# Three-part bf16 split of the resident tables by reading upper halves of fp32 words, with its buffers and semaphores, and new positions for the one-hot builds in the vector engine's round

A Trainium2 kernel in raw Bass, reviewed for correctness before it was run.

## The reference

~~~python
import numpy as np
import jax
import jax.numpy as jnp
def _softmax(x, axis=-1):
    return jax.nn.softmax(x, axis=axis)
def _gelu(x):
    return jax.nn.gelu(x, approximate=True)
def _silu(x):
    return jax.nn.silu(x)
def _sigmoid(x):
    return jax.nn.sigmoid(x)
def _layernorm(x, axis=-1, eps=1e-05):
    m = jnp.mean(x, axis=axis, keepdims=True)
    v = jnp.var(x, axis=axis, keepdims=True)
    return (x - m) / jnp.sqrt(v + eps)
def _scatter_add(tgt, idx, src, axis=0):
    return tgt.at[idx].add(src)
def _segment_sum(src, seg, n):
    return jax.ops.segment_sum(src, seg, n)
kernel_name = 'mk_dlrm_tower_d1_rec_r8_10e807'
def setup_inputs(seed: int=0):
    np.random.seed(seed)
    _w = jnp.asarray
    def _rec_inputs():
        import jax
        import jax.numpy as jnp
        _tk = jax.random.key(seed)
        ids = jnp.stack([jax.random.randint(jax.random.fold_in(_tk, 200 + f), (2048,), 0, v, jnp.int32) for f, v in enumerate([1000, 1250, 1250, 125000, 12500, 12500, 1250, 1000, 12500, 1250, 1250, 1250, 1250, 1250, 12500, 1000, 1000, 1250, 1250, 1250, 12500, 1000, 1250, 1250, 12500, 1000])], axis=1)
        tbl_0 = 0.05 * jax.random.normal(jax.random.fold_in(_tk, 500 + 0), (1000, 128), jnp.float32)
        tbl_1 = 0.05 * jax.random.normal(jax.random.fold_in(_tk, 500 + 1), (1250, 128), jnp.float32)
        tbl_2 = 0.05 * jax.random.normal(jax.random.fold_in(_tk, 500 + 2), (1250, 128), jnp.float32)
        tbl_3 = 0.05 * jax.random.normal(jax.random.fold_in(_tk, 500 + 3), (125000, 128), jnp.float32)
        tbl_4 = 0.05 * jax.random.normal(jax.random.fold_in(_tk, 500 + 4), (12500, 128), jnp.float32)
        tbl_5 = 0.05 * jax.random.normal(jax.random.fold_in(_tk, 500 + 5), (12500, 128), jnp.float32)
        tbl_6 = 0.05 * jax.random.normal(jax.random.fold_in(_tk, 500 + 6), (1250, 128), jnp.float32)
        tbl_7 = 0.05 * jax.random.normal(jax.random.fold_in(_tk, 500 + 7), (1000, 128), jnp.float32)
        tbl_8 = 0.05 * jax.random.normal(jax.random.fold_in(_tk, 500 + 8), (12500, 128), jnp.float32)
        tbl_9 = 0.05 * jax.random.normal(jax.random.fold_in(_tk, 500 + 9), (1250, 128), jnp.float32)
        tbl_10 = 0.05 * jax.random.normal(jax.random.fold_in(_tk, 500 + 10), (1250, 128), jnp.float32)
        tbl_11 = 0.05 * jax.random.normal(jax.random.fold_in(_tk, 500 + 11), (1250, 128), jnp.float32)
        tbl_12 = 0.05 * jax.random.normal(jax.random.fold_in(_tk, 500 + 12), (1250, 128), jnp.float32)
        tbl_13 = 0.05 * jax.random.normal(jax.random.fold_in(_tk, 500 + 13), (1250, 128), jnp.float32)
        tbl_14 = 0.05 * jax.random.normal(jax.random.fold_in(_tk, 500 + 14), (12500, 128), jnp.float32)
        tbl_15 = 0.05 * jax.random.normal(jax.random.fold_in(_tk, 500 + 15), (1000, 128), jnp.float32)
        tbl_16 = 0.05 * jax.random.normal(jax.random.fold_in(_tk, 500 + 16), (1000, 128), jnp.float32)
        tbl_17 = 0.05 * jax.random.normal(jax.random.fold_in(_tk, 500 + 17), (1250, 128), jnp.float32)
        tbl_18 = 0.05 * jax.random.normal(jax.random.fold_in(_tk, 500 + 18), (1250, 128), jnp.float32)
        tbl_19 = 0.05 * jax.random.normal(jax.random.fold_in(_tk, 500 + 19), (1250, 128), jnp.float32)
        tbl_20 = 0.05 * jax.random.normal(jax.random.fold_in(_tk, 500 + 20), (12500, 128), jnp.float32)
        tbl_21 = 0.05 * jax.random.normal(jax.random.fold_in(_tk, 500 + 21), (1000, 128), jnp.float32)
        tbl_22 = 0.05 * jax.random.normal(jax.random.fold_in(_tk, 500 + 22), (1250, 128), jnp.float32)
        tbl_23 = 0.05 * jax.random.normal(jax.random.fold_in(_tk, 500 + 23), (1250, 128), jnp.float32)
        tbl_24 = 0.05 * jax.random.normal(jax.random.fold_in(_tk, 500 + 24), (12500, 128), jnp.float32)
        tbl_25 = 0.05 * jax.random.normal(jax.random.fold_in(_tk, 500 + 25), (1000, 128), jnp.float32)
        _rk = jax.random.fold_in(_tk, 7)
        r_dense_features = -0.000520686 + 1.00062 * jax.random.normal(jax.random.fold_in(_rk, 101), (2048, 128), jnp.float32)
        W_top1 = 0.0405887 * jax.random.normal(jax.random.fold_in(_tk, 801), (607, 512), jnp.float32)
        W_top2 = 0.0441942 * jax.random.normal(jax.random.fold_in(_tk, 802), (512, 256), jnp.float32)
        W_top3 = 0.0625 * jax.random.normal(jax.random.fold_in(_tk, 803), (256, 1), jnp.float32)
        b_top1 = jnp.zeros((512,), jnp.float32)
        b_top2 = jnp.zeros((256,), jnp.float32)
        return (r_dense_features, ids, tbl_0, tbl_1, tbl_2, tbl_3, tbl_4, tbl_5, tbl_6, tbl_7, tbl_8, tbl_9, tbl_10, tbl_11, tbl_12, tbl_13, tbl_14, tbl_15, tbl_16, tbl_17, tbl_18, tbl_19, tbl_20, tbl_21, tbl_22, tbl_23, tbl_24, tbl_25, W_top1, b_top1, W_top2, b_top2, W_top3)
    r_dense_features, ids, tbl_0, tbl_1, tbl_2, tbl_3, tbl_4, tbl_5, tbl_6, tbl_7, tbl_8, tbl_9, tbl_10, tbl_11, tbl_12, tbl_13, tbl_14, tbl_15, tbl_16, tbl_17, tbl_18, tbl_19, tbl_20, tbl_21, tbl_22, tbl_23, tbl_24, tbl_25, W_top1, b_top1, W_top2, b_top2, W_top3 = _rec_inputs()
    def _L0_rec_setup():
        import jax, jax.numpy as jnp
        import numpy as np
        B, F, D = (2048, 26, 128)
        key = jax.random.key(seed)
        k1, k2 = jax.random.split(key)
        dense_features = jax.random.normal(k1, (B, D), dtype=jnp.float32)
        sparse_values = jax.random.normal(k2, (B, F, D), dtype=jnp.float32)
        return {'dense_features': dense_features, 'sparse_values': sparse_values}
    _L0_rec_all = _L0_rec_setup()
    _L0_rec_in = {k: v for k, v in _L0_rec_all.items() if k in ()}
    del _L0_rec_all
    return {'r_dense_features': r_dense_features, 'ids': ids, 'tbl_0': tbl_0, 'tbl_1': tbl_1, 'tbl_2': tbl_2, 'tbl_3': tbl_3, 'tbl_4': tbl_4, 'tbl_5': tbl_5, 'tbl_6': tbl_6, 'tbl_7': tbl_7, 'tbl_8': tbl_8, 'tbl_9': tbl_9, 'tbl_10': tbl_10, 'tbl_11': tbl_11, 'tbl_12': tbl_12, 'tbl_13': tbl_13, 'tbl_14': tbl_14, 'tbl_15': tbl_15, 'tbl_16': tbl_16, 'tbl_17': tbl_17, 'tbl_18': tbl_18, 'tbl_19': tbl_19, 'tbl_20': tbl_20, 'tbl_21': tbl_21, 'tbl_22': tbl_22, 'tbl_23': tbl_23, 'tbl_24': tbl_24, 'tbl_25': tbl_25, 'W_top1': W_top1, 'b_top1': b_top1, 'W_top2': W_top2, 'b_top2': b_top2, 'W_top3': W_top3}
def reference(r_dense_features, ids, tbl_0, tbl_1, tbl_2, tbl_3, tbl_4, tbl_5, tbl_6, tbl_7, tbl_8, tbl_9, tbl_10, tbl_11, tbl_12, tbl_13, tbl_14, tbl_15, tbl_16, tbl_17, tbl_18, tbl_19, tbl_20, tbl_21, tbl_22, tbl_23, tbl_24, tbl_25, W_top1, b_top1, W_top2, b_top2, W_top3):
    import jax
    import jax.numpy as jnp
    def _L0_rec_ref(dense_features, sparse_values):
        import jax, jax.numpy as jnp
        import numpy as np
        B, F, D = (2048, 26, 128)
        sd = jnp.einsum('bfd,bd->bf', sparse_values, dense_features)
        ss = jnp.einsum('bfd,bgd->bfg', sparse_values, sparse_values)
        iu, ju = jnp.triu_indices(F, k=1)
        pairs = ss[:, iu, ju]
        return jnp.concatenate([dense_features, sd, pairs], axis=1)
    e = jnp.stack([tbl_0[ids[:, 0]], tbl_1[ids[:, 1]], tbl_2[ids[:, 2]], tbl_3[ids[:, 3]], tbl_4[ids[:, 4]], tbl_5[ids[:, 5]], tbl_6[ids[:, 6]], tbl_7[ids[:, 7]], tbl_8[ids[:, 8]], tbl_9[ids[:, 9]], tbl_10[ids[:, 10]], tbl_11[ids[:, 11]], tbl_12[ids[:, 12]], tbl_13[ids[:, 13]], tbl_14[ids[:, 14]], tbl_15[ids[:, 15]], tbl_16[ids[:, 16]], tbl_17[ids[:, 17]], tbl_18[ids[:, 18]], tbl_19[ids[:, 19]], tbl_20[ids[:, 20]], tbl_21[ids[:, 21]], tbl_22[ids[:, 22]], tbl_23[ids[:, 23]], tbl_24[ids[:, 24]], tbl_25[ids[:, 25]]], axis=1)
    z = _L0_rec_ref(r_dense_features, e)
    z = z.reshape(z.shape[0], -1)
    h = jnp.concatenate([z, r_dense_features], axis=1)
    h = jnp.maximum(h @ W_top1 + b_top1, 0.0)
    h = jnp.maximum(h @ W_top2 + b_top2, 0.0)
    y = h @ W_top3
    return y
_drawn_inputs = setup_inputs
def setup_inputs(seed=0):
    import zlib
    import numpy as np
    out = dict(_drawn_inputs(seed))
    spreads = {'b_top1': (0.0, 0.1), 'b_top2': (0.0, 0.1)}
    factors = {}
    for name, (base, spread) in spreads.items():
        noise = np.random.default_rng([zlib.crc32(name.encode()), seed]).standard_normal(out[name].shape)
        drawn = base * np.exp(spread * noise) if base else spread * noise
        out[name] = jnp.asarray(drawn.astype(out[name].dtype))
    for name, factor in factors.items():
        out[name] = (out[name] * factor).astype(out[name].dtype)
    return out
~~~

## The kernel before

This version passed the check below.

~~~python
import concourse.bass as bass
from concourse import mybir
from contextlib import ExitStack
F32 = mybir.dt.float32
BF16 = mybir.dt.bfloat16
F16 = mybir.dt.float16
I32 = mybir.dt.int32
ACT = mybir.ActivationFunctionType
ALU = mybir.AluOpType
P = 128
TABLES = 26
VECS = TABLES + 1
SLOTS = 32
SHIFTS = (VECS - 1) // 2
PAIRS = VECS * SHIFTS
VECS_PER_CHUNK = 9
CHUNKS = VECS // VECS_PER_CHUNK
CHUNK = VECS_PER_CHUNK * SHIFTS
QUADS = P // 4
PER_FILL = 4
FILLS = QUADS // PER_FILL
PICKED = [0, 7, 15, 16]
ROWS = 1000
PARTS = 8
ROWS_PER_PART = ROWS // PARTS
SPLIT = 3
GATHERED = [f for f in range(TABLES) if f not in PICKED]
DENSE = len(GATHERED)
ORDER = [*GATHERED, TABLES, *PICKED]
GROUP = 4
GROUPS = [list(range(g, min(g + GROUP, DENSE + 1))) for g in range(0, DENSE + 1, GROUP)]
NG = len(GROUPS)
NP = len(PICKED)
EARLY = 2
L1_GAP, TURN_GAP, PLACE_GAP, GRAM_GAP = range(4)
GAPS = 4
TURN_GAP_AFTER = 1
L2_AFTER = 3
PICKS = NP * PARTS * SPLIT
PICK_SHARES = [7, 6, 12]
PICK_SHARES.append(PICKS // 2 - sum(PICK_SHARES))
PICK_AT = [sum((PICK_SHARES * 2)[:k]) for k in range(2 * GAPS + 1)]
def picks_complete(s, *gaps):
    per_table = PARTS * SPLIT
    return [k for g in gaps for k in range(NP)
            if PICK_AT[s * GAPS + g] < (k + 1) * per_table <= PICK_AT[s * GAPS + g + 1]]
SPLIT_ORDER = [(k, a) for k0 in range(0, NP, 2) for a in range(SPLIT) for k in range(k0, min(k0 + 2, NP))]
TAKEN_ORDER = [(k, a) for k, a in SPLIT_ORDER if a < SPLIT - 1]
def pair_rows():
    rows = []
    for v in range(VECS):
        for k in range(1, SHIFTS + 1):
            a, b = sorted((ORDER[v], ORDER[(v + k) % VECS]))
            if b == TABLES:
                rows.append(P + a)
            else:
                rows.append(P + TABLES + a * TABLES - a * (a + 1) // 2 + b - a - 1)
    return rows
def dlrm_tower(nc, dense, ids, picked_ids, tables, w1_pairs, w1_dense, b1, w2, b2, w3, eye, row_of, out):
    B = dense.shape[0]
    TILES = B // P
    ROUNDS = TILES // 2
    WIDE = 2 * P
    H1, H2 = w2.shape
    M1, M2 = H1 // P, H2 // P
    dense_v = dense.rearrange("(p t) d -> p t d", t=TILES)
    ids_v = ids.rearrange("(p t) f -> p t f", t=TILES)
    out_v = out.rearrange("b o -> o b")
    ctx = ExitStack()
    with ctx:
        def sb(name, shape, dt=F32):
            return ctx.enter_context(nc.sbuf_tensor(name, shape, dt))
        def pb(name, shape):
            return ctx.enter_context(nc.psum_tensor(name, shape, F32))
        def sem(name):
            return ctx.enter_context(nc.semaphore(name))
        ident = sb("ident", [P, P])
        rowid = sb("rowid", [ROWS_PER_PART, PARTS])
        w1p = sb("w1p", [CHUNK, CHUNKS, H1])
        w1d2 = sb("w1d2", [P, 2, H1])
        w1d = sb("w1d", [P, H1])
        w2s = sb("w2s", [P, M1, H2])
        w3s = sb("w3s", [P, M2])
        b1s = sb("b1s", [P, M1])
        b2s = sb("b2s", [P, M2])
        idx = [sb(f"idx{s}", [P, TABLES], I32) for s in range(2)]
        rows = [sb(f"rows{s}", [P, DENSE + 1, P]) for s in range(2)]
        vecs = [sb(f"vecs{s}", [P, P, SLOTS]) for s in range(2)]
        blocks = sb("blocks", [P, QUADS, VECS])
        dots = sb("dots", [P, VECS + SHIFTS, SLOTS])
        packed = sb("packed", [P, PAIRS])
        pairs = sb("pairs", [CHUNK, CHUNKS, P])
        h1 = sb("h1", [P, M1, P])
        h2 = sb("h2", [P, M2, P])
        y = sb("y", [1, P, TILES])
        idb = sb("idb", [ROWS_PER_PART, NP, WIDE], I32)
        idh = sb("idh", [ROWS_PER_PART, NP, WIDE], F16)
        onehot = [sb(f"onehot{k}", [ROWS_PER_PART, PARTS, WIDE], BF16) for k in range(NP)]
        parts = [sb(f"parts{k}", [ROWS_PER_PART, PARTS, SPLIT, P], BF16) for k in range(NP)]
        picks = sb("picks", [P, NP, WIDE])
        left = [sb(f"left{k}", [ROWS_PER_PART, PARTS, P]) for k in range(NP)]
        shifted = dots[:, :, :].rearrange("p a b -> p (a b)")
        shifted = bass.AP(tensor=shifted.tensor, offset=shifted.offset + SLOTS,
                          ap=[list(shifted.ap[0]), [SLOTS + 1, VECS], [SLOTS, SHIFTS]])
        turned = [pb(f"turned{b}", [P, GROUP, P]) for b in range(2)]
        gram = [pb(f"gram{b}", [P, 512]) for b in range(2)]
        picked = [pb(f"picked{b}", [P, 512]) for b in range(2)]
        small = pb("small", [P, 512])
        pre1 = pb("pre1", [P, M1, P])
        pairs_ps = small[0:CHUNK, 0:CHUNKS * P].rearrange("p (c s) -> p c s", c=CHUNKS)
        pre2 = small[:, 0:M2 * P].rearrange("p (m s) -> p m s", m=M2)
        y_ps = small[0:1, CHUNKS * P:(CHUNKS + 1) * P]
        eye_landed = sem("eye_landed")
        rowid_landed = sem("rowid_landed")
        weights_landed = sem("weights_landed")
        table_landed = [sem(f"table_landed{k}") for k in range(NP)]
        part_split = sem("part_split")
        part_taken = sem("part_taken")
        early_ids_landed = sem("early_ids_landed")
        late_ids_landed = sem("late_ids_landed")
        ids_cast = sem("ids_cast")
        onehot_ready = [sem(f"onehot_ready{k}") for k in range(NP)]
        picked_full = [sem(f"picked_full{b}") for b in range(2)]
        picked_kept = [sem(f"picked_kept{b}") for b in range(2)]
        placed = sem("placed")
        idx_landed = [sem(f"idx_landed{s}") for s in range(2)]
        dense_landed = [sem(f"dense_landed{s}") for s in range(2)]
        rows_landed = [[sem(f"rows_landed{s}_{g}") for g in range(NG)] for s in range(2)]
        rows_used = [sem(f"rows_used{s}") for s in range(2)]
        gathers_begun = sem("gathers_begun")
        w1d_summed = sem("w1d_summed")
        pads_zeroed = sem("pads_zeroed")
        turned_full = [sem(f"turned_full{b}") for b in range(2)]
        turned_kept = [sem(f"turned_kept{b}") for b in range(2)]
        gram_full = [sem(f"gram_full{b}") for b in range(2)]
        gram_kept = [sem(f"gram_kept{b}") for b in range(2)]
        dots_ready = sem("dots_ready")
        packed_ready = sem("packed_ready")
        pairs_full = sem("pairs_full")
        pairs_kept = sem("pairs_kept")
        pre1_full = sem("pre1_full")
        h1_ready = sem("h1_ready")
        pre2_full = sem("pre2_full")
        h2_ready = sem("h2_ready")
        y_full = sem("y_full")
        y_kept = sem("y_kept")
        stored = sem("stored")
        WEIGHT_DMAS = 6
        PICK_USES = [(NP + 1) // 2, NP // 2]
        LATE = NP - EARLY
        def load_picked_ids(eng, first, last, r, landed):
            src = picked_ids[first:last, r, :]
            src = bass.AP(tensor=src.tensor, offset=src.offset, ap=[[0, ROWS_PER_PART]] + [list(a) for a in src.ap])
            eng.dma_start(idb[:, first:last, :], src).then_inc(landed, 16)
        block = ctx.enter_context(nc.Block())
        @block.sync
        def _(sp):
            def load_tile(i, s):
                sp.wait_ge(rows_used[s], i + 1)
                sp.dma_start(idx[s][:, :], ids_v[:, i * 2 + s, :]).then_inc(idx_landed[s], 16)
                sp.dma_start(rows[s][:, DENSE, :], dense_v[:, i * 2 + s, :]).then_inc(dense_landed[s], 16)
            def load_table(k):
                src = tables[PICKED[k]].rearrange("(p c) d -> p c d", c=PARTS)
                sp.dma_start(left[k][:, :, :], src).then_inc(table_landed[k], 16)
            def round_(i, builds_early):
                sp.wait_ge(onehot_ready[NP - 1], i + 1)
                load_picked_ids(sp, EARLY, NP, i + 1, late_ids_landed)
                load_tile(i + 1, 0)
                load_tile(i + 1, 1)
                if builds_early:
                    sp.wait_ge(onehot_ready[EARLY - 1], i + 2)
                    load_picked_ids(sp, 0, EARLY, i + 2, early_ids_landed)
            load_tile(0, 0)
            load_table(0)
            sp.dma_start(rowid[:, :], row_of).then_inc(rowid_landed, 16)
            load_picked_ids(sp, 0, EARLY, 0, early_ids_landed)
            for k in range(1, NP):
                load_table(k)
            load_picked_ids(sp, EARLY, NP, 0, late_ids_landed)
            sp.dma_start(ident[:, :], eye).then_inc(eye_landed, 16)
            load_tile(0, 1)
            sp.dma_start(w1d2[:, :, :], w1_dense.rearrange("(a p) n -> p a n", a=2)).then_inc(weights_landed, 16)
            sp.dma_start(w1p[:, :, :], w1_pairs.rearrange("(c p) n -> p c n", c=CHUNKS)).then_inc(weights_landed, 16)
            sp.dma_start(w2s[:, :, :], w2.rearrange("(c p) n -> p c n", p=P)).then_inc(weights_landed, 16)
            with nc.allow_non_contiguous_dma(reason="a few hundred words, once"):
                sp.dma_start(b1s[:, :], b1.rearrange("(c p) -> p c", p=P)).then_inc(weights_landed, 16)
                sp.dma_start(b2s[:, :], b2.rearrange("(c p) -> p c", p=P)).then_inc(weights_landed, 16)
                sp.dma_start(w3s[:, :], w3.rearrange("(c p) o -> p (c o)", p=P)).then_inc(weights_landed, 16)
            sp.wait_ge(onehot_ready[EARLY - 1], 1)
            load_picked_ids(sp, 0, EARLY, 1, early_ids_landed)
            with sp.Fori(0, ROUNDS - 2) as i:
                round_(i, True)
            round_(ROUNDS - 2, False)
            sp.wait_ge(y_kept, TILES)
            sp.dma_start(out_v, y[:, :, :].rearrange("o p t -> o (p t)")).then_inc(stored, 16)
            sp.wait_ge(stored, 16)
        @block.gpsimd
        def _(pool):
            for free in (*rows_used, *turned_kept, *gram_kept, *picked_kept, dots_ready):
                pool.sem_inc(free, 1)
            with pool.Fori(0, ROUNDS) as i:
                for s in range(2):
                    pool.wait_ge(idx_landed[s], (i + 1) * 16)
                    pool.sem_inc(gathers_begun, 1)
                    for g, group in enumerate(GROUPS):
                        for v in group:
                            if v != DENSE:
                                f = ORDER[v]
                                pool.indirect_dma_start(
                                    rows[s][:, v, :], None, tables[f],
                                    bass.IndirectOffsetOnAxis(ap=idx[s][:, f:f + 1], axis=0),
                                ).then_inc(rows_landed[s][g], 16)
        def keep_turned(eng, copy, i, s, bank):
            for g, group in enumerate(GROUPS):
                r = s * NG + g
                if r % 2 == bank:
                    eng.wait_ge(turned_full[bank], i * NG + (r // 2 + 1))
                    dst = vecs[s][:, :, group[0]:group[-1] + 1].rearrange("p (q j) v -> p v j q", j=4)
                    src = turned[bank][:, 0:len(group), :].rearrange("p v (j q) -> p v j q", j=4)
                    copy(dst, src).then_inc(turned_kept[bank], 1)
        def keep_gram(eng, copy, i, s, quadrants):
            for n in range(FILLS):
                eng.wait_ge(gram_full[n % 2], i * FILLS + (s * FILLS // 2 + n // 2 + 1))
                if n == 0:
                    eng.wait_ge(dots_ready, i * 2 + (1 + s))
                for j in quadrants:
                    src = gram[n % 2][32 * j:32 * j + 32, 0:PER_FILL * 4 * VECS]
                    src = src.rearrange("p (q j v) -> p q j v", j=4, v=VECS)[:, :, j, :]
                    last = copy(blocks[32 * j:32 * j + 32, n * PER_FILL:(n + 1) * PER_FILL, :], src)
                last.then_inc(gram_kept[n % 2], 1)
        @block.scalar
        def _(act):
            for k, a in SPLIT_ORDER:
                if a == 0:
                    act.wait_ge(table_landed[k], 16)
                else:
                    act.wait_ge(part_taken, TAKEN_ORDER.index((k, a - 1)) + 1)
                nc.scalar.copy(parts[k][:, :, a, :], left[k][:, :, :]).then_inc(part_split, 1)
            def keep_picked(k, n):
                b = k % 2
                act.wait_ge(picked_full[b], n * PICK_USES[b] + (k // 2 + 1))
                if not (isinstance(n, int) and n == 0):
                    act.wait_ge(placed, n * 2)
                nc.scalar.copy(picks[:, k, :], picked[b][:, 0:WIDE]).then_inc(picked_kept[b], 1)
            def place(i, s):
                dst = vecs[s][:, :, DENSE + 1:VECS].rearrange("p (q j) v -> p v j q", j=4)
                src = picks[:, :, s * P:(s + 1) * P].rearrange("p v (j q) -> p v j q", j=4)
                nc.scalar.copy(dst, src).then_inc(placed, 1)
            def relu_h1(tiles):
                act.wait_ge(pre1_full, tiles + 1)
                for m in range(M1):
                    nc.scalar.activation(h1[:, m, :], pre1[:, m, :], ACT.Relu,
                                         bias=b1s[:, m:m + 1]).then_inc(h1_ready, 1)
            def relu_h2(tiles):
                act.wait_ge(pre2_full, tiles + 1)
                for m in range(M2):
                    nc.scalar.activation(h2[:, m, :], pre2[:, m, :], ACT.Relu,
                                         bias=b2s[:, m:m + 1]).then_inc(h2_ready, 1)
            def keep_y(tiles):
                act.wait_ge(y_full, tiles + 1)
                nc.scalar.copy(y[:, :, bass.ds(tiles, 1)],
                               y_ps.rearrange("o (p t) -> o p t", t=1)).then_inc(y_kept, 1)
            def round_(i, first, picks_next):
                def keep_complete(s, *gaps):
                    if picks_next:
                        for k in picks_complete(s, *gaps):
                            keep_picked(k, i + 1)
                for s in range(2):
                    has_last = s == 1 or not first
                    last_tile = i * 2 + (s - 1)
                    if has_last:
                        relu_h1(last_tile)
                    keep_turned(act, nc.scalar.copy, i, s, 1)
                    if has_last:
                        relu_h2(last_tile)
                    if s == 0:
                        for b in range(2):
                            act.wait_ge(picked_kept[b], i * PICK_USES[b] + (1 + PICK_USES[b]))
                        place(i, 0)
                    keep_gram(act, nc.scalar.copy, i, s, (0, 1))
                    if s == 0:
                        place(i, 1)
                    keep_complete(s, L1_GAP, TURN_GAP, PLACE_GAP)
                    if has_last:
                        keep_y(last_tile)
                    act.wait_ge(dots_ready, i * 2 + (1 + s + 1))
                    nc.scalar.copy(packed[:, :].rearrange("p (v k) -> p v k", k=SHIFTS),
                                   shifted).then_inc(packed_ready, 1)
                    keep_complete(s, GRAM_GAP)
                    act.wait_ge(pairs_full, i * 2 + (s + 1))
                    nc.scalar.copy(pairs[:, :, :], pairs_ps).then_inc(pairs_kept, 1)
            for k in range(NP):
                keep_picked(k, 0)
            act.wait_ge(weights_landed, 16 * WEIGHT_DMAS)
            round_(0, True, True)
            with act.Fori(1, ROUNDS - 1) as i:
                round_(i, False, True)
            round_(ROUNDS - 1, False, False)
            relu_h1(TILES - 1)
            relu_h2(TILES - 1)
            keep_y(TILES - 1)
        @block.vector
        def _(dve):
            for s in range(2):
                nc.vector.memset(vecs[s][:, :, VECS:SLOTS], 0.0).then_inc(pads_zeroed, 1)
            def take(k, a):
                dve.wait_ge(part_split, SPLIT_ORDER.index((k, a)) + 1)
                nc.vector.tensor_tensor(left[k][:, :, :], left[k][:, :, :], parts[k][:, :, a, :],
                                        ALU.subtract).then_inc(part_taken, 1)
            def build(k, n, landed, casts):
                dve.wait_ge(landed, n * 16 + 16)
                if not (isinstance(n, int) and n == 0):
                    b = k % 2
                    dve.wait_ge(picked_full[b], (n - 1) * PICK_USES[b] + (k // 2 + 1))
                nc.vector.tensor_copy(idh[:, k, :], idb[:, k, :]).then_inc(ids_cast, 1)
                dve.wait_ge(ids_cast, casts + 1)
                for c in range(PARTS):
                    last = nc.vector.tensor_scalar(onehot[k][:, c, :], idh[:, k, :], rowid[:, c:c + 1], None,
                                                   ALU.is_equal)
                last.then_inc(onehot_ready[k], 1)
            def round_(i, picks_next, builds_early):
                for s in range(2):
                    keep_turned(dve, nc.vector.tensor_copy, i, s, 0)
                    keep_gram(dve, nc.vector.tensor_copy, i, s, (2, 3))
                    for b in range(2):
                        dve.wait_ge(gram_kept[b], i * (2 * FILLS) + (1 + (s + 1) * FILLS))
                    by_vec = blocks[:, :, :].rearrange("p q v -> p v q")
                    nc.vector.transpose(dots[:, 0:VECS, :], by_vec)
                    nc.vector.transpose(dots[:, VECS:VECS + SHIFTS, :], by_vec[:, 0:SHIFTS, :]).then_inc(dots_ready, 1)
                    if s == 0 and picks_next:
                        for k in range(EARLY, NP):
                            build(k, i + 1, late_ids_landed, i * NP + (NP + EARLY + k - EARLY))
                    if s == 1 and builds_early:
                        for k in range(EARLY):
                            build(k, i + 2, early_ids_landed, i * NP + (NP + EARLY + LATE + k))
            dve.wait_ge(rowid_landed, 16)
            for k in range(NP):
                build(k, 0, early_ids_landed if k < EARLY else late_ids_landed, k)
                for at, step in enumerate(TAKEN_ORDER):
                    if at * NP // len(TAKEN_ORDER) == k:
                        take(*step)
            dve.wait_ge(weights_landed, 16 * WEIGHT_DMAS)
            nc.vector.tensor_tensor(w1d[:, :], w1d2[:, 0, :], w1d2[:, 1, :], ALU.add).then_inc(w1d_summed, 1)
            for k in range(EARLY):
                build(k, 1, early_ids_landed, NP + k)
            with dve.Fori(0, ROUNDS - 2) as i:
                round_(i, True, True)
            round_(ROUNDS - 2, True, False)
            round_(ROUNDS - 1, False, False)
        @block.tensor
        def _(pe):
            def pick(n, first, last):
                for at in range(first, last):
                    k, (a, c) = at // (PARTS * SPLIT), divmod(at % (PARTS * SPLIT), PARTS)
                    b = k % 2
                    begins, ends = at % (PARTS * SPLIT) == 0, (at + 1) % (PARTS * SPLIT) == 0
                    if begins:
                        pe.wait_ge(onehot_ready[k], n + 1)
                        pe.wait_ge(picked_kept[b], n * PICK_USES[b] + (1 + k // 2))
                    if c == 0 and isinstance(n, int) and n == 0:
                        pe.wait_ge(part_split, SPLIT_ORDER.index((k, a)) + 1)
                    product = nc.tensor.matmul(picked[b][:, 0:WIDE], parts[k][:, c, a, :], onehot[k][:, c, :],
                                               start=begins, stop=ends)
                    if ends:
                        product.then_inc(picked_full[b], 1)
            def layer1(tiles, s):
                pe.wait_ge(pairs_kept, tiles + 1)
                dense_t = vecs[s][:, :, DENSE].rearrange("p (q j) -> p j q", j=4)
                for m in range(M1):
                    nc.tensor.matmul(pre1[:, m, :], w1d[:, m * P:(m + 1) * P], dense_t,
                                     start=True, stop=False)
                    for c in range(CHUNKS):
                        last = nc.tensor.matmul(pre1[:, m, :], w1p[:, c, m * P:(m + 1) * P], pairs[:, c, :],
                                                start=False, stop=(c == CHUNKS - 1))
                last.then_inc(pre1_full, 1)
            def layer2(tiles):
                for m in range(M2):
                    for c in range(M1):
                        if m == 0:
                            pe.wait_ge(h1_ready, tiles * M1 + (c + 1))
                        last = nc.tensor.matmul(pre2[:, m, :], w2s[:, c, m * P:(m + 1) * P], h1[:, c, :],
                                                start=(c == 0), stop=(c == M1 - 1))
                last.then_inc(pre2_full, 1)
            def layer3(tiles):
                pe.wait_ge(h2_ready, tiles * M2 + M2)
                for c in range(M2):
                    last = nc.tensor.matmul(y_ps, w3s[:, c:c + 1], h2[:, c, :], start=(c == 0), stop=(c == M2 - 1))
                last.then_inc(y_full, 1)
            def round_(i, first, picks_next):
                for s in range(2):
                    has_last = s == 1 or not first
                    last_tile = i * 2 + (s - 1)
                    def gap(g):
                        if picks_next:
                            pick(i + 1, PICK_AT[s * GAPS + g], PICK_AT[s * GAPS + g + 1])
                    gap(L1_GAP)
                    if has_last:
                        layer1(last_tile, 1 - s)
                    for g, group in enumerate(GROUPS):
                        r = s * NG + g
                        n = sum(v != DENSE for v in group)
                        if n:
                            pe.wait_ge(rows_landed[s][g], i * (16 * n) + 16 * n)
                        if DENSE in group:
                            pe.wait_ge(dense_landed[s], i * 16 + 16)
                        pe.wait_ge(turned_kept[r % 2], i * NG + (1 + r // 2))
                        for k, v in enumerate(group):
                            last = nc.tensor.transpose(turned[r % 2][:, k, :], rows[s][:, v, :], ident[:, :])
                        last.then_inc(turned_full[r % 2], 1)
                        if g == TURN_GAP_AFTER:
                            gap(TURN_GAP)
                        if g == L2_AFTER and has_last:
                            layer2(last_tile)
                    gap(PLACE_GAP)
                    for b in range(2):
                        used = len([r for r in range((s + 1) * NG) if r % 2 == b])
                        pe.wait_ge(turned_kept[b], i * NG + (1 + used))
                    pe.wait_ge(placed, i * 2 + (s + 1))
                    four = vecs[s][:, :, :].rearrange("p (q j) v -> p q j v", j=4)
                    for n in range(FILLS):
                        pe.wait_ge(gram_kept[n % 2], i * (2 * FILLS) + (1 + s * FILLS + n // 2 * 2))
                        for k in range(PER_FILL):
                            q = n * PER_FILL + k
                            last = nc.tensor.matmul(
                                gram[n % 2][:, k * 4 * VECS:(k + 1) * 4 * VECS],
                                four[:, q, :, :].rearrange("p j v -> p (j v)"), four[:, q, :, 0:VECS],
                                start=True, stop=True)
                            if q == 0:
                                last.then_inc(rows_used[s], 1)
                        last.then_inc(gram_full[n % 2], 1)
                    if has_last:
                        layer3(last_tile)
                    gap(GRAM_GAP)
                    pe.wait_ge(packed_ready, i * 2 + (s + 1))
                    if has_last:
                        pe.wait_ge(y_kept, i * 2 + s)
                    for c in range(CHUNKS):
                        last = nc.tensor.transpose(pairs_ps[:, c, :], packed[:, c * CHUNK:(c + 1) * CHUNK], ident[:, :])
                    last.then_inc(pairs_full, 1)
            pick(0, 0, PICKS)
            pe.wait_ge(eye_landed, 16)
            pe.wait_ge(weights_landed, 16 * WEIGHT_DMAS)
            pe.wait_ge(w1d_summed, 1)
            pe.wait_ge(pads_zeroed, 2)
            round_(0, True, True)
            with pe.Fori(1, ROUNDS - 1) as i:
                round_(i, False, True)
            round_(ROUNDS - 1, False, False)
            layer1(TILES - 1, 1)
            layer2(TILES - 1)
            layer3(TILES - 1)
def kernel(**inputs):
    import numpy as _np
    import concourse.bacc as _bacc
    from concourse import mybir as _mybir
    from concourse.bass_utils import run_bass_kernel_spmd as _run
    x = {name: _np.asarray(a) for name, a in inputs.items()}
    w1 = x["W_top1"]
    given = {"dense": x["r_dense_features"], "ids": x["ids"]}
    given |= {f"table{f}": x[f"tbl_{f}"] for f in range(TABLES)}
    rounds = x["ids"].shape[0] // (2 * P)
    given["picked_ids"] = x["ids"][:, PICKED].reshape(P, rounds, 2, NP).transpose(3, 1, 2, 0).reshape(NP, rounds, 2 * P)
    given |= {"w1_pairs": w1[_np.array(pair_rows())],
              "w1_dense": _np.concatenate([w1[:P], w1[-P:]]),
              "b1": x["b_top1"], "w2": x["W_top2"], "b2": x["b_top2"], "w3": x["W_top3"],
              "eye": _np.eye(P, dtype=_np.float32),
              "row_of": _np.arange(ROWS, dtype=_np.float32).reshape(ROWS_PER_PART, PARTS)}
    nc = _bacc.Bacc("TRN2", target_bir_lowering=False, num_devices=1)
    aps, arrays = {}, {}
    for name, a in given.items():
        a = _np.ascontiguousarray(a)
        arrays[f"in_{name}"] = a
        aps[name] = nc.dram_tensor(f"in_{name}", a.shape, _mybir.dt.from_np(a.dtype), kind="ExternalInput").ap()
    out = nc.dram_tensor("out_y", (x["ids"].shape[0], 1), _mybir.dt.float32, kind="ExternalOutput").ap()
    dlrm_tower(nc, aps["dense"], aps["ids"], aps["picked_ids"], [aps[f"table{f}"] for f in range(TABLES)], aps["w1_pairs"],
               aps["w1_dense"], aps["b1"], aps["w2"], aps["b2"], aps["w3"], aps["eye"], aps["row_of"],
               out)
    r = _run(nc, [arrays], core_ids=[0])
    return r.results[0]["out_y"]
~~~

## The change

The split of each resident table into three bf16 parts should stop bouncing between the scalar and vector engines at every step. The leading part becomes the upper 16 bits of each fp32 word, read through a bf16 view, so both engines can start from the landed table. The vector engine computes the remainder into one of two `rest` buffers and writes the third part itself, while the scalar engine copies parts 0 and 1. In the steady rounds, one of the two one-hot builds of each half-round moves forward, between keeping the turned vectors and keeping the gram fills.

~~~diff
--- before.py
+++ after.py
@@ -43,10 +43,8 @@
 def picks_complete(s, *gaps):
     per_table = PARTS * SPLIT
     return [k for g in gaps for k in range(NP)
             if PICK_AT[s * GAPS + g] < (k + 1) * per_table <= PICK_AT[s * GAPS + g + 1]]
-SPLIT_ORDER = [(k, a) for k0 in range(0, NP, 2) for a in range(SPLIT) for k in range(k0, min(k0 + 2, NP))]
-TAKEN_ORDER = [(k, a) for k, a in SPLIT_ORDER if a < SPLIT - 1]
 def pair_rows():
     rows = []
     for v in range(VECS):
         for k in range(1, SHIFTS + 1):
@@ -97,9 +95,10 @@
         idh = sb("idh", [ROWS_PER_PART, NP, WIDE], F16)
         onehot = [sb(f"onehot{k}", [ROWS_PER_PART, PARTS, WIDE], BF16) for k in range(NP)]
         parts = [sb(f"parts{k}", [ROWS_PER_PART, PARTS, SPLIT, P], BF16) for k in range(NP)]
         picks = sb("picks", [P, NP, WIDE])
-        left = [sb(f"left{k}", [ROWS_PER_PART, PARTS, P]) for k in range(NP)]
+        table = [sb(f"table{k}", [ROWS_PER_PART, PARTS, P]) for k in range(NP)]
+        rest = [sb(f"rest{k}", [ROWS_PER_PART, PARTS, P]) for k in range(2)]
         shifted = dots[:, :, :].rearrange("p a b -> p (a b)")
         shifted = bass.AP(tensor=shifted.tensor, offset=shifted.offset + SLOTS,
                           ap=[list(shifted.ap[0]), [SLOTS + 1, VECS], [SLOTS, SHIFTS]])
         turned = [pb(f"turned{b}", [P, GROUP, P]) for b in range(2)]
@@ -113,10 +112,11 @@
         eye_landed = sem("eye_landed")
         rowid_landed = sem("rowid_landed")
         weights_landed = sem("weights_landed")
         table_landed = [sem(f"table_landed{k}") for k in range(NP)]
-        part_split = sem("part_split")
-        part_taken = sem("part_taken")
+        leading_kept = sem("leading_kept")
+        rest_left = sem("rest_left")
+        last_kept = sem("last_kept")
         early_ids_landed = sem("early_ids_landed")
         late_ids_landed = sem("late_ids_landed")
         ids_cast = sem("ids_cast")
         onehot_ready = [sem(f"onehot_ready{k}") for k in range(NP)]
@@ -147,8 +147,10 @@
         stored = sem("stored")
         WEIGHT_DMAS = 6
         PICK_USES = [(NP + 1) // 2, NP // 2]
         LATE = NP - EARLY
+        def upper_half(t):
+            return t[:, :, :].bitcast(BF16).rearrange("p c (d h) -> p c d h", h=2)[:, :, :, 1]
         def load_picked_ids(eng, first, last, r, landed):
             src = picked_ids[first:last, r, :]
             src = bass.AP(tensor=src.tensor, offset=src.offset, ap=[[0, ROWS_PER_PART]] + [list(a) for a in src.ap])
             eng.dma_start(idb[:, first:last, :], src).then_inc(landed, 16)
@@ -160,9 +162,9 @@
                 sp.dma_start(idx[s][:, :], ids_v[:, i * 2 + s, :]).then_inc(idx_landed[s], 16)
                 sp.dma_start(rows[s][:, DENSE, :], dense_v[:, i * 2 + s, :]).then_inc(dense_landed[s], 16)
             def load_table(k):
                 src = tables[PICKED[k]].rearrange("(p c) d -> p c d", c=PARTS)
-                sp.dma_start(left[k][:, :, :], src).then_inc(table_landed[k], 16)
+                sp.dma_start(table[k][:, :, :], src).then_inc(table_landed[k], 16)
             def round_(i, builds_early):
                 sp.wait_ge(onehot_ready[NP - 1], i + 1)
                 load_picked_ids(sp, EARLY, NP, i + 1, late_ids_landed)
                 load_tile(i + 1, 0)
@@ -229,14 +231,13 @@
                     last = copy(blocks[32 * j:32 * j + 32, n * PER_FILL:(n + 1) * PER_FILL, :], src)
                 last.then_inc(gram_kept[n % 2], 1)
         @block.scalar
         def _(act):
-            for k, a in SPLIT_ORDER:
-                if a == 0:
-                    act.wait_ge(table_landed[k], 16)
-                else:
-                    act.wait_ge(part_taken, TAKEN_ORDER.index((k, a - 1)) + 1)
-                nc.scalar.copy(parts[k][:, :, a, :], left[k][:, :, :]).then_inc(part_split, 1)
+            for k in range(NP):
+                act.wait_ge(table_landed[k], 16)
+                nc.scalar.copy(parts[k][:, :, 0, :], upper_half(table[k])).then_inc(leading_kept, 1)
+                act.wait_ge(rest_left, k + 1)
+                nc.scalar.copy(parts[k][:, :, 1, :], upper_half(rest[k % 2])).then_inc(leading_kept, 1)
             def keep_picked(k, n):
                 b = k % 2
                 act.wait_ge(picked_full[b], n * PICK_USES[b] + (k // 2 + 1))
                 if not (isinstance(n, int) and n == 0):
@@ -302,12 +303,18 @@
         @block.vector
         def _(dve):
             for s in range(2):
                 nc.vector.memset(vecs[s][:, :, VECS:SLOTS], 0.0).then_inc(pads_zeroed, 1)
-            def take(k, a):
-                dve.wait_ge(part_split, SPLIT_ORDER.index((k, a)) + 1)
-                nc.vector.tensor_tensor(left[k][:, :, :], left[k][:, :, :], parts[k][:, :, a, :],
-                                        ALU.subtract).then_inc(part_taken, 1)
+            def split(k):
+                dve.wait_ge(table_landed[k], 16)
+                if k >= 2:
+                    dve.wait_ge(leading_kept, 2 * (k - 2) + 2)
+                    dve.wait_ge(last_kept, k - 1)
+                nc.vector.tensor_tensor(rest[k % 2][:, :, :], table[k][:, :, :], upper_half(table[k]),
+                                        ALU.subtract).then_inc(rest_left, 1)
+                dve.wait_ge(rest_left, k + 1)
+                nc.vector.tensor_tensor(parts[k][:, :, 2, :], rest[k % 2][:, :, :], upper_half(rest[k % 2]),
+                                        ALU.subtract).then_inc(last_kept, 1)
             def build(k, n, landed, casts):
                 dve.wait_ge(landed, n * 16 + 16)
                 if not (isinstance(n, int) and n == 0):
                     b = k % 2
@@ -317,29 +324,30 @@
                 for c in range(PARTS):
                     last = nc.vector.tensor_scalar(onehot[k][:, c, :], idh[:, k, :], rowid[:, c:c + 1], None,
                                                    ALU.is_equal)
                 last.then_inc(onehot_ready[k], 1)
+            def builds(i, s, first, last, picks_next, builds_early):
+                if s == 0 and picks_next:
+                    for k in range(EARLY + first, EARLY + last):
+                        build(k, i + 1, late_ids_landed, i * NP + (NP + k))
+                if s == 1 and builds_early:
+                    for k in range(first, last):
+                        build(k, i + 2, early_ids_landed, i * NP + (NP + EARLY + LATE + k))
             def round_(i, picks_next, builds_early):
                 for s in range(2):
                     keep_turned(dve, nc.vector.tensor_copy, i, s, 0)
+                    builds(i, s, 0, 1, picks_next, builds_early)
                     keep_gram(dve, nc.vector.tensor_copy, i, s, (2, 3))
                     for b in range(2):
                         dve.wait_ge(gram_kept[b], i * (2 * FILLS) + (1 + (s + 1) * FILLS))
                     by_vec = blocks[:, :, :].rearrange("p q v -> p v q")
                     nc.vector.transpose(dots[:, 0:VECS, :], by_vec)
                     nc.vector.transpose(dots[:, VECS:VECS + SHIFTS, :], by_vec[:, 0:SHIFTS, :]).then_inc(dots_ready, 1)
-                    if s == 0 and picks_next:
-                        for k in range(EARLY, NP):
-                            build(k, i + 1, late_ids_landed, i * NP + (NP + EARLY + k - EARLY))
-                    if s == 1 and builds_early:
-                        for k in range(EARLY):
-                            build(k, i + 2, early_ids_landed, i * NP + (NP + EARLY + LATE + k))
+                    builds(i, s, 1, LATE if s == 0 else EARLY, picks_next, builds_early)
             dve.wait_ge(rowid_landed, 16)
             for k in range(NP):
                 build(k, 0, early_ids_landed if k < EARLY else late_ids_landed, k)
-                for at, step in enumerate(TAKEN_ORDER):
-                    if at * NP // len(TAKEN_ORDER) == k:
-                        take(*step)
+                split(k)
             dve.wait_ge(weights_landed, 16 * WEIGHT_DMAS)
             nc.vector.tensor_tensor(w1d[:, :], w1d2[:, 0, :], w1d2[:, 1, :], ALU.add).then_inc(w1d_summed, 1)
             for k in range(EARLY):
                 build(k, 1, early_ids_landed, NP + k)
@@ -357,9 +365,12 @@
                     if begins:
                         pe.wait_ge(onehot_ready[k], n + 1)
                         pe.wait_ge(picked_kept[b], n * PICK_USES[b] + (1 + k // 2))
                     if c == 0 and isinstance(n, int) and n == 0:
-                        pe.wait_ge(part_split, SPLIT_ORDER.index((k, a)) + 1)
+                        if a < 2:
+                            pe.wait_ge(leading_kept, 2 * k + a + 1)
+                        else:
+                            pe.wait_ge(last_kept, k + 1)
                     product = nc.tensor.matmul(picked[b][:, 0:WIDE], parts[k][:, c, a, :], onehot[k][:, c, :],
                                                start=begins, stop=ends)
                     if ends:
                         product.then_inc(picked_full[b], 1)
~~~

## The check

The check is the build for the chip, then a run in the instruction-level simulator with its race detector on. The run must end, and the outputs must be finite and agree with the reference within bounds. The ways it can end:

A. it passes
B. a data race: two accesses to the same memory (SBUF, PSUM or DRAM) that nothing orders, a PSUM bank conflict among them
C. a semaphore race: a wait that different increments can meet, or an increment or clear that is not ordered with a wait and can change what the wait sees
D. deadlock or hang: instructions wait on each other for ever, whether the build finds the cycle, the simulator stops, or the run times out
E. NaN or inf turns up in an output or on the way
F. wrong values: finite, but they differ from the reference by more than the check allows
G. a read of memory that was never written or still holds another tile's data, or an access out of bounds
H. the build refuses the kernel: no space, an operand or instruction that the hardware rules do not allow, or a check of the builder such as low-precision accumulation
I. the chip stops the program with an error

## The review, before the run

**Split, data and numerics.** `upper_half` views `[125, 8, 128]` fp32 as `[125, 8, 256]` bf16 and takes the odd elements, which are the high halves on a little-endian layout. Truncation keeps 8 significant bits and leaves at most 16. The second truncation leaves at most 8, so `parts[k][:, :, 2, :]` is exact in bf16. The three parts still sum to the fp32 value. The view starts 2 bytes into a word, and the Trainium skill's "SBUF — State Buffer" page requires only element-size alignment. The mixed fp32/bf16 subtract was already used in the old `take`; the bf16 output is new for it, but nothing is accumulated.

**`table[k]`.** It is written once by DMA. Both readers wait `table_landed[k] >= 16`, and it is never overwritten.

**`rest[k % 2]`.**
- DVE writes it and increments `rest_left` to k+1. ACT and DVE both wait `rest_left >= k + 1` before reading, so the same-engine read-after-write is covered.
- Reuse at k=2 waits `leading_kept >= 2`, ACT's copy of part 1 for k=0, and `last_kept >= 1`, DVE's own read. For k=3 the values are 4 and 2. Both are the exact counts.

**`parts[k]`.** ACT writes slices 0 and 1 while DVE writes slice 2, and the bytes are disjoint. The old version had PE reading one slice while ACT wrote another, and it passed. PE waits `leading_kept >= 2k+a+1` or `last_kept >= k+1`. Each semaphore has a single in-order incrementer.

**Prologue progress.** DVE runs `build(k, 0)` then `split(k)`, needing only unconditional SP loads and ACT's earlier copies. ACT needs only unconditional SP loads and `rest_left`. Neither waits on PE before the split ends, so there is no cycle.

**Moved builds, counts.** Six casts precede the loop. Round i uses cast indices 4i+6 and 4i+7 in s=0, and 4i+8 and 4i+9 in s=1. Program order matches, with k=2 before 3 and k=0 before 1. Round 6 starts at 30 = 6 + 6·4. SP's waits on `onehot_ready[NP - 1]` and `onehot_ready[EARLY - 1]` still imply that the lower k has been cast.

**Moved builds, progress.** This deserves the least trust.
- `build(0, i+2)` now blocks DVE before `keep_gram` in s=1. It needs the early ids of i+2.
- SP issues that load only after `load_tile(i + 1, 1)`, which waits `rows_used[1] >= i+2`. PE raises that at gram `q == 0` of this same half-round.
- That matmul needs `turned_kept`, of which DVE finished its share just before and ACT supplies the rest; `placed >= 2i+2`, from ACT in s=0; and `gram_kept[0] >= 16i+9`, which comes from s=0 alone. It does not need DVE's current `keep_gram`.
- PE's PLACE gap before it covers picks 61 to 73. It includes at=72, which starts k=3 and needs `onehot_ready[3] >= i+2`, built at the end of s=0. It also needs `picked_kept[1] >= 2i+4`, met by ACT's s=0 GRAM gap.
- SP's remaining wait, `onehot_ready[1] >= i+2`, was met in the previous round. DVE may stall, but the load arrives and the cycle never closes.
- `build(2, i+1)` in s=0 needs late ids released by `onehot_ready[3] >= i+1`, from the previous round or the prologue, and pick k=2 of n=i, done in PE round i−1.
- `build(0, i+2)` also waits `picked_full[0] >= 2i+3`. Pick k=0 of n=i+1 ends at 24, inside s=0's PLACE gap.

**Overwrites of `onehot` and `idh`.** The `picked_full` wait orders the last PE read, and through `onehot_ready` the earlier DVE reads.

**Tail.** The last early build is n=7 in loop round 5. Round 6 builds only late n=7, matching SP's `round_(ROUNDS - 2, False)`.

**Space.** SBUF grows by 8 KiB per partition to about 168 KiB, below the roughly 208 KiB usable. PSUM is unchanged, there is one more semaphore, and roughly 70 are in use.

**Residual doubt.** The build must accept a size-changing `bitcast` on an access pattern followed by `rearrange`. Nothing in the shown code used it before.

Chances: A 88%, B 3%, C 1%, D 3%, E 0.5%, F 1%, G 0.5%, H 3%, I 0%.

Forecast: A

## The result

The version passed the check.

## Why

The pass fits the code at each risky place. No run with a line left out is shown, so what each slip would do is worked out from the code and marked not run.

**One-hot build ahead of the gram copies.** In the s=1 half of a loop round, the vector engine stops in `build(0, i+2)` before it begins `keep_gram`.
- The ids it needs are issued by SP after `load_tile(i + 1, 1)`, which waits `rows_used[1] >= i+2`. PE supplies that count in the same half-round, at `if q == 0:`, the first gram matmul.
- Before that matmul PE waits for `gram_kept[0] >= 16i+9`, reached in s=0, and for `turned_kept` and `placed`. The vector engine's share of `turned_kept` precedes the build; the rest comes from the scalar engine.
- So PE reaches the matmul without the vector engine's current `keep_gram`, the ids load, and the build goes on.

The margin is narrow. Fill 2 waits for `gram_kept[0] >= 16i+11`, and after s=0 the scalar engine can add only one of the two missing counts. Had `rows_used` been raised at the last gram matmul, PE would wait at fill 2 for the vector engine, which waits for ids behind SP, which waits for PE. That deadlock is not run.

**Overwriting `onehot`.** `PICK_AT` is 0, 7, 13, 25, 48, 55, 61, 73, 96, and each table takes 24 picks. Pick k=0 of n=i+1 therefore ends in the PLACE gap of s=0, before the s=1 build that waits `picked_full[0] >= 2i+3`. Late k=2 waits `picked_full[0] >= 2i+2`, met in the previous round or the prologue.

**`rest` reused by k and k+2.** `dve.wait_ge(leading_kept, 2 * (k - 2) + 2)` is exact: it covers the scalar engine's second copy for table k−2. One less would count only the part 0 copy and leave the scalar read of `rest` unordered with the overwrite (not run). `dve.wait_ge(last_kept, k - 1)` covers the vector engine's own read.

**Same-engine read of `rest`.** `dve.wait_ge(rest_left, k + 1)` stands between the two subtracts. The Trainium skill's "VectorE: DVE Perf Modes" page says that the pipeline drain does not make such a read safe.

**PE's reads of `parts`.** `leading_kept` is incremented only by the scalar engine, alternating parts 0 and 1, so `2 * k + a + 1` names one copy. `last_kept >= k+1` names the third part. Later picks need no further wait, as the parts do not change.

**Numerics.** Element 1 of each bf16 pair is the high half of the fp32 word. Truncation leaves 8, then at most 8, then at most 8 significant bits, so both subtracts are exact for these inputs. Index 0 would take low mantissa bits as a bf16 number and give wrong or non-finite parts (not run).

**Cast counts.** The literal cast indices follow program order: six casts before the loop, then 4i+6 to 4i+9, and each build waits for `casts + 1`.

The pass also settles that the builder accepts the size-changing `bitcast` followed by `rearrange`. It does not settle whether the moved builds save time; in s=1 the vector engine now waits for a DMA that is issued only after the gram fills begin. Nor does it show which waits are strictly necessary.

## On a chip

The bf16 views start 2 bytes into a word; the Trainium skill's "SBUF — State Buffer" page reports such reads exact on trn2 for VectorE, but its list of SBUF reads measured for start alignment does not name ScalarE, which also copies through `upper_half`. The page's rule permits the access by element alignment; no chip run of this kernel is shown, nor any timing.

## The review in hindsight

The forecast was right. The deciding step was following the moved build back through SP to PE: "That matmul needs `turned_kept`", `placed` and `gram_kept[0] >= 16i+9`, then "It does not need DVE's current `keep_gram`." That ruled out, with real counts, the cycle the change came closest to creating.

The exact counts for `rest` reuse (2 and 1, then 4 and 2) closed the race just as firmly. The doubt about `bitcast` was fairly left open, since nothing in the shown code used it before; only the build could answer it.

Two small flaws did not matter. The review did not say how thin the margin is: at fill 2 PE does need the vector engine's `keep_gram`, so the argument holds only because `rows_used` is raised before fill 2, at `q == 0`. And "roughly 70" semaphores is loose: the kernel's own `sem(...)` calls come to 62.

## What to carry to other kernels

When a step that waits for a load is moved earlier in one engine's stream, follow that load back through its issuer to the event that releases it, and check that the event does not need anything the moved step now delays. Where engines share a two-slot buffer, check that the reuse waits cover every reader of the old contents, each counted to its last read, not just any increment from that engine. For a split that reads halves of a word, count the significant bits left after each step to see whether every part is exact.
